# A change to a kernel

A Trainium2 kernel in raw Bass for eight cores. Each change is traced through the code before it is run; then its result is given, and at the end why.

## The inputs

From the reference program:

~~~python
kernel_name = 'mk_cond_resid_d2_seqx_r8_51d876'
~~~

The reference program's inputs, by name, type and shape, before any split over the cores:

~~~text
x: float32 [8, 128, 256]
cond_2048: float32 [8, 256]
L0_cond_Wq: float32 [128, 128]
L0_cond_Wo: float32 [128, 128]
L1_cond_ada_w: float32 [256, 1536]
L1_cond_ada_b: float32 [1536]
L1_cond_qkv_w: float32 [256, 6144]
L1_cond_qkv_b: float32 [6144]
L1_cond_out_w: float32 [2048, 256]
L1_cond_out_b: float32 [256]
L1_cond_ffn_w1: float32 [256, 1024]
L1_cond_ffn_b1: float32 [1024]
L1_cond_ffn_w2: float32 [1024, 256]
L1_cond_ffn_b2: float32 [256]
~~~

## The kernel

This version passes the check below.

~~~python
from contextlib import ExitStack
import concourse.bass as bass
from concourse import mybir
F32 = mybir.dt.float32
F32R = mybir.dt.float32r
ALU = mybir.AluOpType
ACT = mybir.ActivationFunctionType
AX = mybir.AxisListType
P = 128
CORES = 8
T = 256
D = 128
NH0, DK = 8, 16
NH1, DH = 16, 128
DIM, INNER, MLP = T, NH1 * DH, 4 * T
KT = DIM // P
NEG = 1e30
LN_EPS = 1e-6
HEAD_ROWS = 32
MASK_ROW = DK
MAX_ROW = DK + 1
TILES = 2
TILE_HEADS = NH0 // TILES
HALF_SCALE1 = float(DH) ** -0.25
ROW = 32
ROWS = P // ROW
PAIRS = NH1 // 2
HPG = 4
GROUPS = NH1 // HPG
MB = MLP // P
AT = 4
V_STEPS = (0, 3, 5)
V_RAW, V_RING = 3, 2
SPLIT_MB = MB - 2
FIRST_BUSY, LN_BUSY = 6, (2, 1)
X_IN, W_REP, ROLES = 0, T, T + TILES * P
FRONT = ROLES + 4
MASK, TEMB, ADA_B, QKV_B, B1 = 0, T, T + 2, T + 14, T + 62
TABLE = T + 70
def row_roles():
    import numpy as np
    t = np.zeros((P, 4), np.float32)
    for j in range(TILE_HEADS):
        o = j * HEAD_ROWS
        t[o:o + DK, 0] = DK ** -0.5
        t[o + MASK_ROW] = NEG, -NEG, 1.0, 1.0
        t[o + MAX_ROW] = 0.0, 1.0, 0.0, 1.0
    return t
def build_program(nc, front, table, rows, wo_t, ada_w, w_qk, w_v, w_out, w_1, w_2, out):
    ctx = ExitStack()
    with ctx:
        def sb(name, shape, dt=F32):
            return ctx.enter_context(nc.sbuf_tensor(name, shape, dt))
        semaphores = {}
        def s(name):
            if name not in semaphores:
                semaphores[name] = ctx.enter_context(nc.semaphore("s_" + name))
            return semaphores[name]
        head = sb("head", [P, FRONT])
        x_in = head[:, X_IN:X_IN + T]
        w_rep = head[:, W_REP:ROLES].rearrange("p (g n) -> p g n", g=TILES)
        w_q = head[:, W_REP:ROLES].rearrange("p (h r) -> p h r", r=HEAD_ROWS)[:, :, 0:DK]
        role = head[:, ROLES:ROLES + 4]
        tab = sb("tab", [P, TABLE])
        mask_bc = tab[:, MASK:MASK + T]
        row_b = sb("row_b", [P, 2, P])
        temb = tab[:, TEMB:TEMB + KT]
        qkv_b = tab[:, QKV_B:QKV_B + 3 * NH1]
        ident = sb("ident", [P, P])
        ada = sb("ada", [P, 3, KT, 2 * DIM])
        temb_wide = sb("temb_wide", [P, KT, ROW])
        mod_rows = sb("mod_rows", [P, 2, P])
        gate_rows = sb("gate_rows", [P, 2, P])
        mod = sb("mod", [P, 8])
        mod_b = sb("mod_b", [P, 8])
        gate_bc = sb("gate_bc", [P, 2, DIM])
        epsilon = sb("epsilon", [P, 1])
        stats = sb("stats", [P, 2, 6])
        moments = sb("moments", [P, 2, 2])
        power = sb("power", [P, 1])
        variance = sb("variance", [P, 2])
        rstd = sb("rstd", [P, 2])
        w_o = sb("w_o", [P, 2, 2, P])
        ones_c = sb("ones_c", [P, 2, 32])
        ones = nc.const_aps.tensor(1.0, [P, P], F32)
        left = sb("left", [P, TILES, T])
        right = sb("right", [P, TILES, T])
        key_mask = sb("key_mask", [P, T])
        left_max = sb("left_max", [P, TILES, T])
        max_cols = sb("max_cols", [P, TILES, 2, P])
        v_cols = sb("v_cols", [P, 2, NH0, 2, 32])
        inv_sum0 = sb("inv_sum0", [P, 2, P])
        context0 = sb("context0", [P, 2, P])
        xm = sb("xm", [P, DIM])
        exp0 = sb("exp0", [P, NH0, 2, T])
        w1 = exp0[:, 0:4, :, :].rearrange("p h k t -> p (h k t)").rearrange("p (k n) -> p k n", k=KT)
        w2 = exp0[:, 4:8, :, :].rearrange("p h k t -> p (h k t)").rearrange("p (m n) -> p m n", m=MB)
        wqk = sb("wqk", [P, PAIRS, KT, 4, DH])
        wv = sb("wv", [P, V_RAW, KT, HPG * DH])
        wv_h = sb("wv_h", [P, V_RING, KT, HPG * DH], F32R)
        wv_l = sb("wv_l", [P, V_RING, KT, HPG * DH], F32R)
        wo = sb("wo", [P, GROUPS, HPG, DIM])
        x1_h = sb("x1_h", [P, KT, D], F32R)
        x1_l = sb("x1_l", [P, KT, D], F32R)
        w2_h = sb("w2_h", [P, MB, DIM], F32R)
        w2_l = sb("w2_l", [P, MB, DIM], F32R)
        qk = sb("qk", [P, 2, 4, D])
        v_sb = sb("v_sb", [P, 2, HPG * DH])
        nmax1 = sb("nmax1", [P, 2, 2])
        qk_b = sb("qk_b", [P, 2 * NH1])
        sum1 = sb("sum1", [P, 2, 2])
        inv1 = sb("inv1", [P, 2, 2])
        x2 = sb("x2", [P, DIM])
        warm = sb("warm", [P, 4])
        xn = sb("xn", [P, DIM])
        x1 = sb("x1", [P, KT, D])
        x2_t = sb("x2_t", [P, KT, D])
        result = sb("result", [P, DIM])
        prob = sb("prob", [P, 2, 2, D])
        prob_t = sb("prob_t", [P, 2, 2 * D])
        at = sb("at", [P, AT, 2, D])
        x_gate = sb("x_gate", [P, DIM])
        x_base = sb("x_base", [P, DIM])
        hidden = sb("hidden", [P, MB, D])
        hidden_h = sb("hidden_h", [P, MB, D], F32R)
        hidden_l = sb("hidden_l", [P, MB, D], F32R)
        psum = ctx.enter_context(nc.psum_tensor("psum", [P, 8, 512], F32))
        banks = [psum[:, i, :] for i in range(8)]
        bank_z, bank_values, bank_warm = banks[4:6], banks[6], banks[7]
        bank_out0, bank_sums, bank_context = banks[0], (banks[1], banks[3]), (banks[2], banks[4])
        bank_rows, bank_mod, bank_gates = (banks[6], banks[3], banks[6]), (banks[6], banks[5]), [banks[i] for i in (3, 5, 7, 2)]
        bank_x1 = (banks[4], banks[1])
        bank_qk = (banks[6], banks[1])
        bank_v = banks[2]
        bank_s = banks[3:5]
        bank_t, bank_o = (banks[5], banks[6]), banks[7]
        bank_a = [banks[0]] * (PAIRS - 2) + [banks[1], banks[2]]
        bank_x2 = banks[3:5]
        bank_h = [banks[i] for i in (6, 1, 2, 5)]
        bank_f = banks[0]
        def three(pe, dst, ah, al, bh, bl, start, stop):
            pe.matmul(dst, al, bh, start=start, stop=False)
            pe.matmul(dst, ah, bl, start=False, stop=False)
            return pe.matmul(dst, ah, bh, start=False, stop=stop)
        def ln_moments(dve, l, src, ready, count):
            dve.wait_ge(ready, count)
            dve.bn_stats(stats[:, l, :], src).then_inc(s(f"ln_sums{l}"), 1)
            dve.wait_ge(s(f"ln_sums{l}"), 1)
            dve.bn_aggr(moments[:, l, :], stats[:, l, :]).then_inc(s(f"ln_moments{l}"), 1)
        def ln_rstd(pool, l):
            pool.wait_ge(s(f"ln_moments{l}"), 1)
            if l == 0:
                pool.wait_ge(s("powers"), 2)
            pool.tensor_tensor(variance[:, l:l + 1], moments[:, l, 1:2], epsilon[:, :], ALU.add).then_inc(s(f"ln_variance{l}"), 1)
            pool.wait_ge(s(f"ln_variance{l}"), 1)
            pool.tensor_tensor(rstd[:, l:l + 1], variance[:, l:l + 1], power[:, :], ALU.pow).then_inc(s(f"ln_rstd{l}"), 1)
        def ln_normal(dve, l, src):
            dve.wait_ge(s(f"ln_rstd{l}"), 1)
            for k in range(KT):
                half = slice(k * P, (k + 1) * P)
                dve.tensor_scalar(xn[:, half], src[:, half], moments[:, l, 0:1], rstd[:, l:l + 1],
                                  ALU.subtract, ALU.mult).then_inc(s(f"ln_normal{l}"), 1)
        def ln_turn(pe, l, bank):
            for k in range(KT):
                pe.wait_ge(s(f"ln_normal{l}"), k + 1)
                pe.transpose(bank[k][:, 0:P], xn[:, k * P:(k + 1) * P], ident[:, :]).then_inc(s(f"ln_turned{l}"), 1)
        def ln_modulate_act(act, l, k, bank, dst):
            act.wait_ge(s("modulation"), l + 1)
            act.wait_ge(s(f"ln_turned{l}"), k + 1)
            act.activation(dst[:, k, :], bank[k][:, 0:P], ACT.Identity, bias=mod[:, 4 * l + k:4 * l + k + 1],
                           scale=mod[:, 4 * l + 2 + k:4 * l + 3 + k]).then_inc(s(f"ln_modulated{l}_{k}"), 1)
        def ln_modulate_dve(dve, l, k, bank, dst):
            dve.wait_ge(s("modulation"), l + 1)
            dve.wait_ge(s(f"ln_turned{l}"), k + 1)
            dve.tensor_scalar(dst[:, k, :], bank[k][:, 0:P], mod[:, 4 * l + 2 + k:4 * l + 3 + k], mod[:, 4 * l + k:4 * l + k + 1],
                              ALU.mult, ALU.add).then_inc(s(f"ln_modulated{l}_{k}"), 1)
        blk = ctx.enter_context(nc.Block())
        @blk.sync
        def _(sp):
            def load_ada(part):
                sp.dma_start(ada[:, part, :, :].rearrange("p k n -> p (k n)"), ada_w[part]).then_inc(s(f"ld_ada{part}"), 16)
            def load_qk(p):
                sp.dma_start(wqk[:, p, :, :, :].rearrange("p k w n -> p (k w n)"), w_qk[p])\
                  .then_inc(s(f"ld_qk{p}"), 16)
            def load_chunk(what, g):
                if what == "v" and g >= V_RAW:
                    sp.wait_ge(s("wv_split"), 2 * (g - V_RAW + 1))
                dst = (wv[:, g % V_RAW, :, :] if what == "v" else wo[:, g, :, :]).rearrange("p a n -> p (a n)")
                sp.dma_start(dst, (w_v if what == "v" else w_out)[g]).then_inc(s(f"ld_{what}{g}"), 16)
            sp.dma_start(head[:, :], front).then_inc(s("ld_front"), 16)
            sp.dma_start(tab[:, :], table).then_inc(s("ld_table"), 16)
            sp.wait_ge(s("ld_front"), 16)
            load_ada(0)
            sp.dma_start(w_o[:, :, :, :], wo_t).then_inc(s("ld_w_o"), 16)
            load_qk(0)
            load_ada(1)
            load_qk(1)
            load_chunk("v", 0)
            sp.dma_start(row_b[:, :, :].rearrange("p a n -> p (a n)"), rows).then_inc(s("ld_rows"), 16)
            load_chunk("o", 0)
            load_qk(2)
            load_chunk("v", 1)
            load_qk(3)
            load_chunk("o", 1)
            load_qk(4)
            load_chunk("v", 2)
            load_ada(2)
            sp.wait_ge(s("weighed"), 2)
            sp.wait_ge(s("qk_biased"), 2)
            sp.dma_start(w2.rearrange("p m n -> p (m n)"), w_2).then_inc(s("ld_w2"), 16)
            sp.wait_ge(s("qk_biased"), 3)
            load_qk(5)
            load_chunk("o", 2)
            sp.wait_ge(s("qk_biased"), 4)
            load_qk(6)
            load_chunk("v", 3)
            sp.wait_ge(s("qk_biased"), 5)
            load_qk(7)
            load_chunk("o", 3)
            sp.wait_ge(s("qk_biased"), 6)
            sp.dma_start(w1.rearrange("p k n -> p (k n)"), w_1).then_inc(s("ld_w1"), 16)
            sp.wait_ge(s("result"), 1)
            sp.dma_start(out, result[:, :]).then_inc(s("stored"), 16)
            sp.wait_ge(s("stored"), 16)
        @blk.gpsimd
        def _(pool):
            pool.memset(ident[:, :], 0.0).then_inc(s("zeroed"), 1)
            pool.memset(ones_c[:, :, :], 0.0).then_inc(s("zeroed"), 1)
            pool.wait_ge(s("zeroed"), 2)
            pool.affine_select(out=ident[:, :], in_=ident[:, :], compare_op=ALU.not_equal, fill=1.0, base=0,
                               pattern=[[-1, P]], channel_multiplier=1).then_inc(s("constants"), 1)
            for a in range(2):
                pool.memset(ones_c[:, a, 16 * a:16 * a + 16], 1.0).then_inc(s("constants"), 1)
            pool.memset(max_cols[:, :, :, :], 0.0).then_inc(s("max_columns_zeroed"), 1)
            pool.memset(v_cols[:, :, :, :, :], 0.0).then_inc(s("value_columns_zeroed"), 1)
            pool.memset(epsilon[:, :], LN_EPS).then_inc(s("powers"), 1)
            pool.memset(power[:, :], -0.5).then_inc(s("powers"), 1)
            pool.wait_ge(s("ld_table"), 16)
            for l in range(2):
                last = pool.tensor_scalar(mod_b[:, 4 * l:4 * l + 4], tab[:, ADA_B + 6 * l:ADA_B + 6 * l + 4], 1.0, 0.0,
                                          ALU.mult, ALU.add)
            last.then_inc(s("mod_b_copied"), 1)
            pool.wait_ge(s("mod_b_copied"), 1)
            scales = mod_b[:, :].rearrange("p (l i) -> p l i", l=2)[:, :, 2:4]
            pool.tensor_scalar(scales, scales, 1.0, None, ALU.add).then_inc(s("mod_b"), 1)
            pool.tensor_scalar(temb_wide[:, :, :], temb[:, :].unsqueeze(2).to_broadcast([P, KT, ROW]), 1.0, None, ALU.mult)\
                .then_inc(s("temb_wide"), 1)
            pool.tensor_scalar(qk_b[:, :].rearrange("p (h w) -> p w h", w=2),
                               qkv_b[:, 0:2 * NH1].rearrange("p (w h) -> p w h", w=2), HALF_SCALE1, None, ALU.mult)                .then_inc(s("qk_bias"), 1)
            pool.wait_ge(s("rows_read"), 2)
            pool.tensor_tensor(gate_rows[:, 1, :], gate_rows[:, 0, :], row_b[:, 1, :], ALU.mult).then_inc(s("gate_bias_rows"), 1)
            def wv_low(g):
                for k in range(KT):
                    pool.wait_ge(s("wv_high"), 2 * g + k + 1)
                    pool.tensor_tensor(wv_l[:, g % V_RING, k, :], wv[:, g % V_RAW, k, :], wv_h[:, g % V_RING, k, :].bitcast(F32), ALU.subtract)\
                        .then_inc(s("wv_split"), 1)
            def gate_wo(g):
                pool.wait_ge(s(f"ld_o{g}"), 16)
                for i in range(2):
                    two = slice(2 * i, 2 * i + 2)
                    pool.tensor_tensor(wo[:, g, two, :], wo[:, g, two, :],
                                       gate_bc[:, 0, :].unsqueeze(1).to_broadcast([P, 2, DIM]), ALU.mult)\
                        .then_inc(s("weights_gated"), 1)
            def gate_w2(i):
                two = slice(2 * i, 2 * i + 2)
                pool.tensor_tensor(w2[:, two, :], w2[:, two, :], gate_bc[:, 1, :].unsqueeze(1).to_broadcast([P, 2, DIM]),
                                   ALU.mult).then_inc(s("w2_gated"), 1)
            ln_rstd(pool, 0)
            wv_low(0)
            pool.wait_ge(s("gates"), ROWS)
            gate_wo(0)
            wv_low(1)
            gate_wo(1)
            wv_low(2)
            pool.wait_ge(s("ld_w2"), 16)
            for i in range(MB // 2):
                gate_w2(i)
            gate_wo(2)
            wv_low(3)
            gate_wo(3)
            for i in range(SPLIT_MB // 2):
                two = slice(2 * i, 2 * i + 2)
                pool.wait_ge(s("w2_high"), i + 1)
                pool.tensor_tensor(w2_l[:, two, :], w2[:, two, :], w2_h[:, two, :].bitcast(F32), ALU.subtract)\
                    .then_inc(s("w2_split"), 1)
            ln_rstd(pool, 1)
            pool.wait_ge(s("ln_modulated1_0"), 1)
            pool.tensor_tensor(x_base[:, :], x_base[:, :], x2[:, :], ALU.add).then_inc(s("x_base"), 1)
        @blk.tensor
        def _(pe):
            def keep_busy(n, bank):
                for _ in range(n):
                    pe.matmul(bank[:, 0:P], ones, ones, start=True, stop=True)
            def keep_busy_in_strips(n, bank):
                for _ in range(n):
                    for j in range(ROWS):
                        pe.matmul(bank[ROW * j:ROW * (j + 1), 0:P], ones[:, 0:ROW], ones, start=True, stop=True)
            def queries(g):
                if g == 0:
                    pe.wait_ge(s("ld_front"), 16)
                pe.matmul(bank_z[g][:, 0:T], w_rep[:, g, :], x_in[:, :], start=True, stop=True).then_inc(s("queries"), 1)
            def values():
                for k in range(2):
                    mm = pe.matmul(bank_values[:, k * P:(k + 1) * P], x_in[:, k * P:(k + 1) * P], w_q,
                                   start=True, stop=True)
                mm.then_inc(s("values"), 1)
            def scores_qk(g):
                pe.wait_ge(s("left"), g + 1)
                pe.wait_ge(s("right"), g + 1)
                for k in range(2):
                    for j in range(TILE_HEADS):
                        o = HEAD_ROWS * j
                        if g == 1 and k == 0 and j == 2:
                            pe.wait_ge(s("value_columns"), 1)
                        mm = pe.matmul(banks[TILE_HEADS * g + j][:, k * T:(k + 1) * T],
                                       left[o:o + MAX_ROW, g, k * P:(k + 1) * P], right[o:o + MAX_ROW, g, :],
                                       start=True, stop=True)
                        if k == 1:
                            mm.then_inc(s("scores_q"), 1)
            def max_rows(g):
                pe.wait_ge(s("row_max"), TILE_HEADS * (g + 1))
                if g == 0:
                    pe.wait_ge(s("constants"), 3)
                for k in range(2):
                    mm = pe.transpose(banks[TILE_HEADS * g][:, k * P:(k + 1) * P], max_cols[:, g, k, :], ident[:, :])
                mm.then_inc(s("max_rows"), 1)
            def scores_kq(g):
                pe.wait_ge(s("left_with_max"), g + 1)
                for k in range(2):
                    for j in range(TILE_HEADS):
                        o = HEAD_ROWS * j
                        mm = pe.matmul(banks[TILE_HEADS * g + j][:, k * T:(k + 1) * T],
                                       right[o:o + MAX_ROW + 1, g, k * P:(k + 1) * P],
                                       left_max[o:o + MAX_ROW + 1, g, :], start=True, stop=True)
                        if k == 1:
                            mm.then_inc(s("scores_k"), 1)
            def rows_of(part, last=True):
                if part == 0:
                    pe.wait_ge(s("temb_wide"), 1)
                pe.wait_ge(s(f"ld_ada{part}"), 16)
                for k in range(KT):
                    for j in range(ROWS):
                        mm = pe.matmul(bank_rows[part][ROW * j:ROW * (j + 1), 0:P], temb_wide[:, k, :],
                                       ada[:, part, k, j * P:(j + 1) * P], start=(k == 0), stop=(last and k == KT - 1))
                if last:
                    mm.then_inc(s("rows"), 1)
            def gate_rows_of():
                rows_of(1, last=False)
                pe.wait_ge(s("ld_rows"), 16)
                for j in range(ROWS):
                    mm = pe.matmul(bank_rows[1][ROW * j:ROW * (j + 1), 0:P], ones[ROW * j:ROW * j + 1, 0:ROW],
                                   row_b[ROW * j:ROW * j + 1, 0, :], start=False, stop=True)
                mm.then_inc(s("rows"), 1)
            def turn_modulation(l):
                pe.wait_ge(s("rows_read"), 1 if l == 0 else 3)
                pe.transpose(bank_mod[l][:, 0:P], mod_rows[:, l, :], ident[:, :]).then_inc(s("modulation_turned"), 1)
            def spread():
                pe.wait_ge(s("rows_read"), 2)
                pe.wait_ge(s("gate_bias_rows"), 1)
                for a in range(2):
                    for j in range(ROWS):
                        mm = pe.matmul(bank_gates[j][:, a * P:(a + 1) * P], ones[ROW * j:ROW * j + 1, :],
                                       gate_rows[ROW * j:ROW * j + 1, a, :], start=True, stop=True)
                mm.then_inc(s("spread"), 1)
            def weigh(bank, a, k, columns):
                for half in range(2):
                    for j in range(4):
                        h = 4 * a + j
                        mm = pe.matmul(bank[32 * j:32 * j + 32, 0:P], columns(k, h, half),
                                       exp0[:, h, k, half * P:(half + 1) * P],
                                       start=(k == 0 and half == 0), stop=(k == 1 and half == 1))
                return mm
            def sums(a):
                for k in range(2):
                    pe.wait_ge(s("exps"), TILE_HEADS if a == 0 else TILE_HEADS + k + 1)
                    mm = weigh(bank_sums[a], a, k, lambda k, h, half: ones_c[:, half, :])
                mm.then_inc(s("summed"), 1)
            def context(a):
                for k in range(2):
                    mm = weigh(bank_context[a], a, k, lambda k, h, half: v_cols[:, k, h, half, :])
                mm.then_inc(s("weighed"), 1)
            def add_input():
                pe.wait_ge(s("exps"), 1)
                pe.matmul(bank_out0[:, 0:T], ident[:, :], x_in[:, :], start=True, stop=False)
            def project(a):
                pe.wait_ge(s("normalised"), a + 1)
                if a == 0:
                    pe.wait_ge(s("ld_w_o"), 16)
                for half in range(2):
                    mm = pe.matmul(bank_out0[:, half * P:(half + 1) * P], w_o[:, a, half, :], context0[:, a, :],
                                   start=False, stop=(a == 1 and half == 1))
                mm.then_inc(s("projected"), 1)
            def busy_after(h, bank, strips=0):
                pe.wait_ge(s("row_max"), h)
                keep_busy(2 - strips, bank)
                keep_busy_in_strips(strips, bank)
            keep_busy(FIRST_BUSY, bank_warm)
            for g in range(TILES):
                queries(g)
            values()
            scores_qk(0)
            scores_qk(1)
            for h in range(TILE_HEADS - 1):
                busy_after(h + 1, banks[h], (2, 2, 1)[h])
            max_rows(0)
            keep_busy(2, banks[1])
            scores_kq(0)
            busy_after(TILE_HEADS + 2, banks[TILE_HEADS + 1])
            max_rows(1)
            add_input()
            scores_kq(1)
            sums(0)
            context(0)
            sums(1)
            context(1)
            project(0)
            project(1)
            rows_of(0)
            gate_rows_of()
            turn_modulation(0)
            keep_busy(1, bank_warm)
            ln_turn(pe, 0, bank_x1)
            spread()
            def project_qk(p):
                pe.wait_ge(s(f"ld_qk{p}"), 16)
                if p >= 2:
                    pe.wait_ge(s("qk_biased"), p - 1)
                for w in range(4):
                    for k in range(KT):
                        mm = pe.matmul(bank_qk[p % 2][:, w * D:(w + 1) * D], wqk[:, p, k, w, :], x1[:, k, :],
                                       start=(k == 0), stop=(k == KT - 1))
                mm.then_inc(s("qk_products"), 1)
            def project_first_qk():
                pe.wait_ge(s("ld_qk0"), 16)
                for k in range(KT):
                    pe.wait_ge(s(f"ln_modulated0_{k}"), 1)
                    for w in range(4):
                        mm = pe.matmul(bank_qk[0][:, w * D:(w + 1) * D], wqk[:, 0, k, w, :], x1[:, k, :],
                                       start=(k == 0 and w == 0), stop=(k == KT - 1 and w == 3))
                mm.then_inc(s("qk_products"), 1)
            def project_v(g):
                if g:
                    pe.wait_ge(s("v_read"), g)
                pe.wait_ge(s("wv_split"), 2 * (g + 1))
                if g == 0:
                    pe.wait_ge(s("x1_split"), 1)
                    pe.wait_ge(s("residuals"), ROWS)
                for k in range(KT):
                    mm = three(pe, bank_v[:, :], x1_h[:, k, :], x1_l[:, k, :], wv_h[:, g % V_RING, k, :],
                               wv_l[:, g % V_RING, k, :], k == 0, k == KT - 1)
                mm.then_inc(s("v_products"), 1)
            def scores(p):
                if p >= 2:
                    pe.wait_ge(s("exps1"), p - 1)
                pe.wait_ge(s("qk_biased"), p + 1)
                if p == 0:
                    pe.wait_ge(s("residuals"), ROWS)
                for a in range(2):
                    mm = pe.matmul(bank_s[p % 2][:, a * D:(a + 1) * D], qk[:, p % 2, 2 * a, :], qk[:, p % 2, 2 * a + 1, :],
                                   start=True, stop=True)
                mm.then_inc(s("scores"), 1)
            def turn(p):
                pe.wait_ge(s("probs"), p + 1)
                if 1 <= p < PAIRS - 1:
                    pe.wait_ge(s("probs_t"), p)
                for a in range(2):
                    mm = pe.transpose(bank_t[p // (PAIRS - 1)][:, a * D:(a + 1) * D], prob[:, p % 2, a, :], ident[:, :])
                mm.then_inc(s("probs_turned"), 1)
            def attend(p):
                pe.wait_ge(s("probs_t"), p + 1)
                pe.wait_ge(s("v_read"), p // 2 + 1)
                if p == 0:
                    pe.wait_ge(s("layer0_kept"), 1)
                if 0 < p < PAIRS - 2:
                    pe.wait_ge(s("attention"), p)
                for a in range(2):
                    j = 2 * (p % 2) + a
                    mm = pe.matmul(bank_a[p][:, a * D:(a + 1) * D], v_sb[:, (p // 2) % 2, j * DH:(j + 1) * DH],
                                   prob_t[:, p % 2, a * D:(a + 1) * D], start=True, stop=True)
                mm.then_inc(s("attended"), 1)
            def out_project(p):
                pe.wait_ge(s("attention"), p + 1)
                pe.wait_ge(s("weights_gated"), p + 1)
                for a in range(2):
                    mm = pe.matmul(bank_o[:, 0:DIM], at[:, p % AT, a, :], wo[:, p // 2, 2 * (p % 2) + a, :],
                                   start=(p == 0 and a == 0), stop=(p == PAIRS - 1 and a == 1))
                mm.then_inc(s("out_products"), 1)
            project_first_qk()
            project_qk(1)
            scores(0)
            project_v(0)
            scores(1)
            for p in range(PAIRS - 2):
                project_qk(p + 2)
                turn(p)
                if p in V_STEPS:
                    project_v(1 + V_STEPS.index(p))
                else:
                    out_project(p - 1 - sum(v < p for v in V_STEPS[1:]))
                attend(p)
                scores(p + 2)
            turn(PAIRS - 2)
            out_project(PAIRS - 5)
            attend(PAIRS - 2)
            out_project(PAIRS - 4)
            turn(PAIRS - 1)
            out_project(PAIRS - 3)
            attend(PAIRS - 1)
            out_project(PAIRS - 2)
            out_project(PAIRS - 1)
            rows_of(2)
            turn_modulation(1)
            keep_busy(LN_BUSY[0], bank_h[1])
            ln_turn(pe, 1, bank_x2)
            keep_busy(LN_BUSY[1], bank_h[1])
            def first_ffn_in():
                pe.wait_ge(s("ld_w1"), 16)
                for k in range(KT):
                    pe.wait_ge(s(f"ln_modulated1_{k}"), 1)
                    for m in range(2):
                        mm = pe.matmul(bank_h[m][:, 0:D], w1[:, k, m * P:(m + 1) * P], x2_t[:, k, :],
                                       start=(k == 0), stop=(k == KT - 1))
                        if k == KT - 1:
                            mm.then_inc(s("hidden_products"), 1)
            def ffn_in(m):
                if m >= len(bank_h):
                    pe.wait_ge(s("hidden"), m - len(bank_h) + 1)
                for k in range(KT):
                    mm = pe.matmul(bank_h[m % len(bank_h)][:, 0:D], w1[:, k, m * P:(m + 1) * P], x2_t[:, k, :],
                                   start=(k == 0), stop=(k == KT - 1))
                mm.then_inc(s("hidden_products"), 1)
            def ffn_out(m):
                start, stop = m == 0, m == MB - 1
                if m < SPLIT_MB:
                    pe.wait_ge(s("w2_split"), m // 2 + 1)
                    pe.wait_ge(s("hidden_low"), m + 1)
                    three(pe, bank_f[:, 0:DIM], hidden_h[:, m, :], hidden_l[:, m, :], w2_h[:, m, :], w2_l[:, m, :],
                          start, stop)
                else:
                    pe.wait_ge(s("w2_gated"), m // 2 + 1)
                    pe.wait_ge(s("hidden"), m + 1)
                    mm = pe.matmul(bank_f[:, 0:DIM], hidden[:, m, :], w2[:, m, :], start=start, stop=stop)
                if m == MB - 1:
                    mm.then_inc(s("ffn_products"), 1)
            first_ffn_in()
            ffn_in(2)
            for m in range(MB):
                if m + 3 < MB:
                    ffn_in(m + 3)
                ffn_out(m)
        @blk.scalar
        def _(act):
            act.activation(warm[:, 0:1], ones[:, 0:1], ACT.Exp)
            act.wait_ge(s("ld_front"), 16)
            act.wait_ge(s("ld_table"), 16)
            act.activation(key_mask[:, :], mask_bc[:, :], ACT.Identity, bias=role[:, 1:2], scale=role[:, 0:1])\
               .then_inc(s("key_mask"), 1)
            def exponentials(h):
                act.wait_ge(s("scores_k"), h + 1)
                act.activation(exp0[:, h, :, :].rearrange("p k t -> p (k t)"), banks[h][:, :], ACT.Exp)\
                   .then_inc(s("exps"), 1)
            def value_columns():
                act.wait_ge(s("values"), 1)
                act.wait_ge(s("value_columns_zeroed"), 1)
                v = bank_values[:, 0:2 * P].rearrange("p (k h e) -> p k h e", k=2, h=NH0)
                for half in range(2):
                    for k in range(2):
                        last = act.activation(v_cols[:, k, :, half, 16 * half:16 * half + 16], v[:, k, :, :], ACT.Copy)
                last.then_inc(s("value_columns"), 1)
            value_columns()
            for h in range(TILE_HEADS):
                exponentials(h)
            for k in range(2):
                act.wait_ge(s("scores_k"), NH0)
                act.activation(exp0[:, TILE_HEADS:NH0, k, :], psum[:, TILE_HEADS:NH0, k * T:(k + 1) * T], ACT.Exp)\
                   .then_inc(s("exps"), 1)
            def read_rows(part, dst):
                act.wait_ge(s("rows"), part + 1)
                act.activation(dst, bank_rows[part][:, 0:P], ACT.Copy).then_inc(s("rows_read"), 1)
            for k in range(KT):
                act.wait_ge(s("ld_v0"), 16)
                act.activation(wv_h[:, 0, k, :], wv[:, 0, k, :], ACT.Copy).then_inc(s("wv_high"), 1)
            read_rows(0, mod_rows[:, 0, :])
            read_rows(1, gate_rows[:, 0, :])
            ln_modulate_act(act, 0, 0, bank_x1, x1)
            act.wait_ge(s("ln_normal0"), KT)
            act.activation(xm[:, :], bank_out0[:, 0:T], ACT.Copy).then_inc(s("layer0_kept"), 1)
            act.wait_ge(s("spread"), 1)
            for j in range(ROWS):
                act.activation(gate_bc[:, j // 2, j % 2 * P:(j % 2 + 1) * P], bank_gates[j][:, 0:P], ACT.Copy)\
                   .then_inc(s("gates"), 1)
            def softmax_exp(p):
                act.wait_ge(s("row_max1"), p + 1)
                if p >= 2:
                    act.wait_ge(s("probs_turned"), p - 1)
                    act.wait_ge(s("inverse_sums1"), p - 1)
                for a in range(2):
                    last = act.activation(prob[:, p % 2, a, :], bank_s[p % 2][:, a * D:(a + 1) * D], ACT.Exp,
                                          bias=nmax1[:, p % 2, a:a + 1], scale=1.0, accum_out=sum1[:, p % 2, a:a + 1])
                last.then_inc(s("exps1"), 1)
            def softmax_scale(p):
                act.wait_ge(s("inverse_sums1"), p + 1)
                for a in range(2):
                    last = act.activation(prob[:, p % 2, a, :], prob[:, p % 2, a, :], ACT.Copy, scale=inv1[:, p % 2, a:a + 1])
                last.then_inc(s("probs"), 1)
            def wv_high(g, k):
                act.wait_ge(s(f"ld_v{g}"), 16)
                if g >= V_RING:
                    act.wait_ge(s("v_products"), g - V_RING + 1)
                act.activation(wv_h[:, g % V_RING, k, :], wv[:, g % V_RAW, k, :], ACT.Copy).then_inc(s("wv_high"), 1)
            def w2_high(i):
                act.wait_ge(s("w2_gated"), i + 1)
                act.activation(w2_h[:, 2 * i:2 * i + 2, :], w2[:, 2 * i:2 * i + 2, :], ACT.Copy).then_inc(s("w2_high"), 1)
            def values_out(g):
                act.wait_ge(s("v_products"), g + 1)
                if g >= 2:
                    act.wait_ge(s("attended"), 2 * (g - 1))
                act.activation(v_sb[:, g % 2, :], bank_v[:, :], ACT.Copy).then_inc(s("v_read"), 1)
            def probs_out(p):
                act.wait_ge(s("probs_turned"), p + 1)
                if p >= 2:
                    act.wait_ge(s("attended"), p - 1)
                act.activation(prob_t[:, p % 2, :], bank_t[p // (PAIRS - 1)][:, 0:2 * D], ACT.Copy).then_inc(s("probs_t"), 1)
            wv_high(1, 0)
            wv_high(1, 1)
            softmax_exp(0)
            softmax_scale(0)
            values_out(0)
            softmax_exp(1)
            softmax_scale(1)
            for p in range(PAIRS - 2):
                probs_out(p)
                if p in V_STEPS:
                    values_out(1 + V_STEPS.index(p))
                if p in (0, 4):
                    for k in range(KT):
                        wv_high(2 + p // 4, k)
                if p == 2:
                    w2_high(0)
                    w2_high(1)
                if p == 3:
                    w2_high(2)
                if p == PAIRS - 3:
                    probs_out(PAIRS - 2)
                softmax_exp(p + 2)
                softmax_scale(p + 2)
            probs_out(PAIRS - 1)
            act.activation(warm[:, 1:2], nmax1[:, 0, 0:1], ACT.Gelu)
            read_rows(2, mod_rows[:, 1, :])
            ln_modulate_act(act, 1, 1, bank_x2, x2_t)
            for m in range(MB):
                act.wait_ge(s("hidden_products"), m + 1)
                act.activation(hidden[:, m, :], bank_h[m % len(bank_h)][:, 0:D], ACT.Gelu,
                               bias=tab[:, B1 + m:B1 + m + 1], scale=1.0).then_inc(s("hidden"), 1)
        @blk.vector
        def _(dve):
            def left_operand(g):
                dve.wait_ge(s("queries"), g + 1)
                dve.scalar_tensor_tensor(left[:, g, :], bank_z[g][:, 0:T], role[:, 2:3], mask_bc[:, :], ALU.add, ALU.mult)\
                   .then_inc(s("left"), 1)
            def right_operand(g):
                if g == 0:
                    dve.wait_ge(s("key_mask"), 1)
                dve.scalar_tensor_tensor(right[:, g, :], bank_z[g][:, 0:T], role[:, 3:4], key_mask[:, :], ALU.add, ALU.mult)\
                   .then_inc(s("right"), 1)
            def row_max(h):
                g, j = divmod(h, TILE_HEADS)
                if h == 0:
                    dve.wait_ge(s("max_columns_zeroed"), 1)
                dve.wait_ge(s("scores_q"), h + 1)
                dve.tensor_reduce(max_cols[:, g, :, HEAD_ROWS * j + MAX_ROW],
                                  banks[h][:, :].rearrange("p (k t) -> p k t", k=2), AX.X, ALU.max, negate=True)\
                   .then_inc(s("row_max"), 1)
            def left_with_max(g):
                dve.wait_ge(s("max_rows"), g + 1)
                dve.tensor_tensor(left_max[:, g, :], banks[TILE_HEADS * g][:, 0:T], left[:, g, :], ALU.add)\
                   .then_inc(s("left_with_max"), 1)
            def divide(a):
                dve.wait_ge(s("summed"), a + 1)
                dve.reciprocal(inv_sum0[:, a, :], bank_sums[a][:, 0:P]).then_inc(s("inverse_sums"), 1)
                dve.wait_ge(s("inverse_sums"), a + 1)
                dve.wait_ge(s("weighed"), a + 1)
                dve.tensor_tensor(context0[:, a, :], bank_context[a][:, 0:P], inv_sum0[:, a, :], ALU.mult)\
                   .then_inc(s("normalised"), 1)
            def modulation(l):
                dve.wait_ge(s("modulation_turned"), l + 1)
                if l == 0:
                    dve.wait_ge(s("mod_b"), 1)
                dve.tensor_tensor(mod[:, 4 * l:4 * l + 4], bank_mod[l][:, 0:P].rearrange("p (j r) -> p j r", j=ROWS)[:, :, 0],
                                  mod_b[:, 4 * l:4 * l + 4], ALU.add).then_inc(s("modulation"), 1)
            dve.wait_ge(s("ld_table"), 16)
            for g in range(TILES):
                left_operand(g)
                right_operand(g)
            for h in range(TILE_HEADS + 1):
                row_max(h)
            left_with_max(0)
            for h in range(TILE_HEADS + 1, NH0):
                row_max(h)
            left_with_max(1)
            divide(0)
            divide(1)
            ln_moments(dve, 0, bank_out0[:, 0:T], s("projected"), 2)
            ln_normal(dve, 0, bank_out0)
            modulation(0)
            ln_modulate_dve(dve, 0, 1, bank_x1, x1)
            def qk_biased(p):
                dve.wait_ge(s("qk_products"), p + 1)
                if p >= 2:
                    dve.wait_ge(s("scores"), p - 1)
                if p == 0:
                    dve.wait_ge(s("qk_bias"), 1)
                dve.scalar_tensor_tensor(qk[:, p % 2, :, :], bank_qk[p % 2][:, :].rearrange("p (w n) -> p w n", w=4), HALF_SCALE1,
                                         qk_b[:, 4 * p:4 * p + 4].unsqueeze(2).to_broadcast([P, 4, D]), ALU.mult, ALU.add)                   .then_inc(s("qk_biased"), 1)
            def softmax_max(p):
                dve.wait_ge(s("scores"), p + 1)
                if p >= 2:
                    dve.wait_ge(s("exps1"), p - 1)
                dve.tensor_reduce(nmax1[:, p % 2, :], bank_s[p % 2][:, 0:2 * D].rearrange("p (a t) -> p a t", a=2),
                                  AX.X, ALU.max, negate=True).then_inc(s("row_max1"), 1)
            def softmax_divide(p):
                dve.wait_ge(s("exps1"), p + 1)
                if p >= 2:
                    dve.wait_ge(s("probs"), p - 1)
                dve.reciprocal(inv1[:, p % 2, :], sum1[:, p % 2, :]).then_inc(s("inverse_sums1"), 1)
            def attention_biased(p):
                dve.wait_ge(s("attended"), p + 1)
                if p >= AT:
                    dve.wait_ge(s("out_products"), p - AT + 1)
                dve.tensor_tensor(at[:, p % AT, :, :], bank_a[p][:, 0:2 * D].rearrange("p (a n) -> p a n", a=2),
                                  qkv_b[:, 2 * NH1 + 2 * p:2 * NH1 + 2 * p + 2].unsqueeze(2).to_broadcast([P, 2, D]),
                                  ALU.add).then_inc(s("attention"), 1)
            def residuals():
                dve.wait_ge(s("layer0_kept"), 1)
                for j in range(ROWS):
                    half = slice(j % 2 * P, (j % 2 + 1) * P)
                    dve.wait_ge(s("gates"), j + 1)
                    dve.tensor_tensor((x_gate if j < 2 else x_base)[:, half], bank_gates[j][:, P:2 * P], xm[:, half], ALU.add)\
                       .then_inc(s("residuals"), 1)
            dve.wait_ge(s("ln_modulated0_0"), 1)
            dve.wait_ge(s("ln_modulated0_1"), 1)
            dve.tensor_copy(x1_h[:, :, :], x1[:, :, :]).then_inc(s("x1_high"), 1)
            dve.wait_ge(s("x1_high"), 1)
            dve.tensor_tensor(x1_l[:, :, :], x1[:, :, :], x1_h[:, :, :].bitcast(F32), ALU.subtract).then_inc(s("x1_split"), 1)
            qk_biased(0)
            residuals()
            qk_biased(1)
            softmax_max(0)
            softmax_divide(0)
            softmax_max(1)
            softmax_divide(1)
            qk_biased(2)
            for p in range(PAIRS - 2):
                if p:
                    qk_biased(p + 2)
                softmax_max(p + 2)
                attention_biased(p)
                softmax_divide(p + 2)
            attention_biased(PAIRS - 2)
            attention_biased(PAIRS - 1)
            dve.wait_ge(s("out_products"), PAIRS)
            dve.tensor_tensor(x2[:, :], bank_o[:, 0:DIM], x_gate[:, :], ALU.add).then_inc(s("attention_out"), 1)
            ln_moments(dve, 1, x2[:, :], s("attention_out"), 1)
            modulation(1)
            ln_normal(dve, 1, x2)
            ln_modulate_dve(dve, 1, 0, bank_x2, x2_t)
            for m in range(SPLIT_MB):
                dve.wait_ge(s("hidden"), m + 1)
                dve.tensor_copy(hidden_h[:, m, :], hidden[:, m, :]).then_inc(s("hidden_high"), 1)
                dve.wait_ge(s("hidden_high"), m + 1)
                dve.tensor_tensor(hidden_l[:, m, :], hidden[:, m, :], hidden_h[:, m, :].bitcast(F32), ALU.subtract)\
                   .then_inc(s("hidden_low"), 1)
            dve.wait_ge(s("ffn_products"), 1)
            dve.wait_ge(s("x_base"), 1)
            dve.tensor_tensor(result[:, :], bank_f[:, 0:DIM], x_base[:, :], ALU.add).then_inc(s("result"), 1)
def lay_out(inputs):
    import numpy as np
    c = np.ascontiguousarray
    i = {k: np.asarray(v) for k, v in inputs.items()}
    wq_t = i["L0_cond_Wq"].T
    rep = np.zeros((P, NH0, HEAD_ROWS), np.float32)
    rep[:, :, 0:DK] = wq_t.reshape(P, NH0, DK)
    wo_t = np.zeros((4, 2, DK, 2, 2, D), np.float32)
    for half in range(2):
        wo_t[:, half, :, :, half, :] = i["L0_cond_Wo"].T.reshape(2, 4, DK, D).transpose(1, 2, 0, 3)
    ada_w = i["L1_cond_ada_w"].reshape(KT, P, 6, DIM)[:, :, [0, 1, 2, 5, 3, 4]].reshape(KT, P, 3, 2 * DIM).transpose(2, 1, 0, 3)
    ada_w = ada_w.reshape(3, P, KT * 2 * DIM)
    qkv = i["L1_cond_qkv_w"].reshape(KT, P, 3, NH1, DH)
    w_qk = qkv[:, :, 0:2].reshape(KT, P, 2, PAIRS, 2, DH).transpose(3, 1, 0, 4, 2, 5).reshape(PAIRS, P, KT * 4 * DH)
    w_v = qkv[:, :, 2].reshape(KT, P, GROUPS, HPG * DH).transpose(2, 1, 0, 3).reshape(GROUPS, P, KT * HPG * DH)
    w_out = i["L1_cond_out_w"].reshape(GROUPS, HPG, DH, DIM).transpose(0, 2, 1, 3).reshape(GROUPS, P, HPG * DIM)
    shared = {
        "wo_t": wo_t.reshape(P, 2, 2, D),
        "ada_w": c(ada_w),
        "w_qk": c(w_qk), "w_v": c(w_v), "w_out": c(w_out),
        "w_1": c(i["L1_cond_ffn_w1"].reshape(KT, P, MLP).transpose(1, 0, 2).reshape(P, KT * MLP)),
        "w_2": c(i["L1_cond_ffn_w2"].reshape(MB, P, DIM).transpose(1, 0, 2).reshape(P, MB * DIM)),
        "rows": c(np.repeat(np.concatenate([i["L1_cond_ada_b"][2 * DIM:3 * DIM], i["L1_cond_ada_b"][5 * DIM:6 * DIM],
                                            i["L1_cond_out_b"], i["L1_cond_ffn_b2"]])
                            .reshape(2, ROWS, P).transpose(1, 0, 2).reshape(ROWS, 2 * P), ROW, axis=0)),
    }
    cores = []
    for b in range(CORES):
        front = np.concatenate([i["x"][b], rep.reshape(P, TILES * P), row_roles()], axis=1)
        table = np.concatenate([
            np.broadcast_to(i["cond_2048"][b], (P, T)), i["cond_2048"][b].reshape(KT, P).T,
            i["L1_cond_ada_b"].reshape(12, P).T, i["L1_cond_qkv_b"].reshape(3 * NH1, DH).T,
            i["L1_cond_ffn_b1"].reshape(MB, P).T], axis=1)
        cores.append({"front": c(front), "table": c(table), **shared})
    return cores
def kernel(**inputs):
    import numpy as np
    import concourse.bacc as bacc
    from concourse.bass_utils import run_bass_kernel_spmd
    nc = bacc.Bacc("TRN2", target_bir_lowering=False, num_devices=CORES)
    cores = lay_out(inputs)
    aps = {n: nc.dram_tensor(n + "_dram", a.shape, mybir.dt.from_np(a.dtype), kind="ExternalInput").ap()
           for n, a in cores[0].items()}
    aps["out"] = nc.dram_tensor("out_dram", (D, DIM), F32, kind="ExternalOutput").ap()
    build_program(nc, **aps)
    result = run_bass_kernel_spmd(nc, [{n + "_dram": a for n, a in core.items()} for core in cores],
                                  core_ids=list(range(CORES)))
    return np.stack([result.results[b]["out_dram"] for b in range(CORES)])
~~~

## The check

Each version is built for the chip and then run in the instruction-level simulator with its race detector on. The run must end, and the outputs must be finite and agree with the reference within bounds. A version can fail by a data race, a semaphore race, a deadlock, NaN or inf, wrong values, a read of memory that it has not written, or a refusal by the build. The simulator fills memory that was never written with NaN and refuses most reads of bytes that still belong to an earlier tile.

## Change 1, to the kernel above

~~~diff
--- before.py
+++ after.py
@@ -128,7 +128,7 @@
         banks = [psum[:, i, :] for i in range(8)]
         bank_z, bank_values, bank_warm = banks[4:6], banks[6], banks[7]
         bank_out0, bank_sums, bank_context = banks[0], (banks[1], banks[3]), (banks[2], banks[4])
-        bank_rows, bank_mod, bank_gates = (banks[6], banks[3], banks[6]), (banks[6], banks[5]), [banks[i] for i in (3, 5, 7, 2)]
+        bank_rows, bank_mod, bank_gates = (banks[1], banks[6], banks[6]), (banks[5], banks[5]), [banks[i] for i in (3, 5, 7, 2)]
         bank_x1 = (banks[4], banks[1])
         bank_qk = (banks[6], banks[1])
         bank_v = banks[2]
@@ -191,12 +191,12 @@
             sp.dma_start(tab[:, :], table).then_inc(s("ld_table"), 16)
             sp.wait_ge(s("ld_front"), 16)
             load_ada(0)
+            load_ada(1)
             sp.dma_start(w_o[:, :, :, :], wo_t).then_inc(s("ld_w_o"), 16)
+            sp.dma_start(row_b[:, :, :].rearrange("p a n -> p (a n)"), rows).then_inc(s("ld_rows"), 16)
             load_qk(0)
-            load_ada(1)
             load_qk(1)
             load_chunk("v", 0)
-            sp.dma_start(row_b[:, :, :].rearrange("p a n -> p (a n)"), rows).then_inc(s("ld_rows"), 16)
             load_chunk("o", 0)
             load_qk(2)
             load_chunk("v", 1)
@@ -247,7 +247,10 @@
                 .then_inc(s("temb_wide"), 1)
             pool.tensor_scalar(qk_b[:, :].rearrange("p (h w) -> p w h", w=2),
                                qkv_b[:, 0:2 * NH1].rearrange("p (w h) -> p w h", w=2), HALF_SCALE1, None, ALU.mult)                .then_inc(s("qk_bias"), 1)
+            pool.wait_ge(s("ld_rows"), 16)
             pool.wait_ge(s("rows_read"), 2)
+            pool.tensor_tensor(gate_rows[:, 0, :], gate_rows[:, 0, :], row_b[:, 0, :], ALU.add).then_inc(s("gate_bias_rows"), 1)
+            pool.wait_ge(s("gate_bias_rows"), 1)
             pool.tensor_tensor(gate_rows[:, 1, :], gate_rows[:, 0, :], row_b[:, 1, :], ALU.mult).then_inc(s("gate_bias_rows"), 1)
             def wv_low(g):
                 for k in range(KT):
@@ -326,6 +329,7 @@
                 mm.then_inc(s("max_rows"), 1)
             def scores_kq(g):
                 pe.wait_ge(s("left_with_max"), g + 1)
+                pe.wait_ge(s("rows_read"), g + 1)
                 for k in range(2):
                     for j in range(TILE_HEADS):
                         o = HEAD_ROWS * j
@@ -334,29 +338,25 @@
                                        left_max[o:o + MAX_ROW + 1, g, :], start=True, stop=True)
                         if k == 1:
                             mm.then_inc(s("scores_k"), 1)
-            def rows_of(part, last=True):
+            def rows_of(part):
                 if part == 0:
                     pe.wait_ge(s("temb_wide"), 1)
+                if part < 2:
+                    pe.wait_ge(s("row_max"), (2, 7)[part])
                 pe.wait_ge(s(f"ld_ada{part}"), 16)
                 for k in range(KT):
                     for j in range(ROWS):
                         mm = pe.matmul(bank_rows[part][ROW * j:ROW * (j + 1), 0:P], temb_wide[:, k, :],
-                                       ada[:, part, k, j * P:(j + 1) * P], start=(k == 0), stop=(last and k == KT - 1))
-                if last:
-                    mm.then_inc(s("rows"), 1)
-            def gate_rows_of():
-                rows_of(1, last=False)
-                pe.wait_ge(s("ld_rows"), 16)
-                for j in range(ROWS):
-                    mm = pe.matmul(bank_rows[1][ROW * j:ROW * (j + 1), 0:P], ones[ROW * j:ROW * j + 1, 0:ROW],
-                                   row_b[ROW * j:ROW * j + 1, 0, :], start=False, stop=True)
+                                       ada[:, part, k, j * P:(j + 1) * P], start=(k == 0), stop=(k == KT - 1))
                 mm.then_inc(s("rows"), 1)
             def turn_modulation(l):
+                if l == 0:
+                    pe.wait_ge(s("row_max"), 6)
                 pe.wait_ge(s("rows_read"), 1 if l == 0 else 3)
                 pe.transpose(bank_mod[l][:, 0:P], mod_rows[:, l, :], ident[:, :]).then_inc(s("modulation_turned"), 1)
             def spread():
                 pe.wait_ge(s("rows_read"), 2)
-                pe.wait_ge(s("gate_bias_rows"), 1)
+                pe.wait_ge(s("gate_bias_rows"), 2)
                 for a in range(2):
                     for j in range(ROWS):
                         mm = pe.matmul(bank_gates[j][:, a * P:(a + 1) * P], ones[ROW * j:ROW * j + 1, :],
@@ -400,12 +400,14 @@
             values()
             scores_qk(0)
             scores_qk(1)
-            for h in range(TILE_HEADS - 1):
-                busy_after(h + 1, banks[h], (2, 2, 1)[h])
+            busy_after(1, banks[0], 2)
+            rows_of(0)
+            busy_after(3, banks[2], 2)
             max_rows(0)
-            keep_busy(2, banks[1])
+            keep_busy(2, banks[3])
             scores_kq(0)
-            busy_after(TILE_HEADS + 2, banks[TILE_HEADS + 1])
+            turn_modulation(0)
+            rows_of(1)
             max_rows(1)
             add_input()
             scores_kq(1)
@@ -415,12 +417,9 @@
             context(1)
             project(0)
             project(1)
-            rows_of(0)
-            gate_rows_of()
-            turn_modulation(0)
-            keep_busy(1, bank_warm)
+            spread()
+            keep_busy(2, bank_qk[0])
             ln_turn(pe, 0, bank_x1)
-            spread()
             def project_qk(p):
                 pe.wait_ge(s(f"ld_qk{p}"), 16)
                 if p >= 2:
@@ -567,28 +566,30 @@
                     for k in range(2):
                         last = act.activation(v_cols[:, k, :, half, 16 * half:16 * half + 16], v[:, k, :, :], ACT.Copy)
                 last.then_inc(s("value_columns"), 1)
+            def read_rows(part, dst):
+                act.wait_ge(s("rows"), part + 1)
+                act.activation(dst, bank_rows[part][:, 0:P], ACT.Copy).then_inc(s("rows_read"), 1)
             value_columns()
-            for h in range(TILE_HEADS):
-                exponentials(h)
+            read_rows(0, mod_rows[:, 0, :])
+            exponentials(0)
+            exponentials(1)
+            read_rows(1, gate_rows[:, 0, :])
+            exponentials(2)
+            exponentials(3)
             for k in range(2):
                 act.wait_ge(s("scores_k"), NH0)
                 act.activation(exp0[:, TILE_HEADS:NH0, k, :], psum[:, TILE_HEADS:NH0, k * T:(k + 1) * T], ACT.Exp)\
                    .then_inc(s("exps"), 1)
-            def read_rows(part, dst):
-                act.wait_ge(s("rows"), part + 1)
-                act.activation(dst, bank_rows[part][:, 0:P], ACT.Copy).then_inc(s("rows_read"), 1)
             for k in range(KT):
                 act.wait_ge(s("ld_v0"), 16)
                 act.activation(wv_h[:, 0, k, :], wv[:, 0, k, :], ACT.Copy).then_inc(s("wv_high"), 1)
-            read_rows(0, mod_rows[:, 0, :])
-            read_rows(1, gate_rows[:, 0, :])
-            ln_modulate_act(act, 0, 0, bank_x1, x1)
-            act.wait_ge(s("ln_normal0"), KT)
+            act.wait_ge(s("ln_sums0"), 1)
             act.activation(xm[:, :], bank_out0[:, 0:T], ACT.Copy).then_inc(s("layer0_kept"), 1)
             act.wait_ge(s("spread"), 1)
             for j in range(ROWS):
                 act.activation(gate_bc[:, j // 2, j % 2 * P:(j % 2 + 1) * P], bank_gates[j][:, 0:P], ACT.Copy)\
                    .then_inc(s("gates"), 1)
+            ln_modulate_act(act, 0, 0, bank_x1, x1)
             def softmax_exp(p):
                 act.wait_ge(s("row_max1"), p + 1)
                 if p >= 2:
@@ -697,12 +698,13 @@
             left_with_max(0)
             for h in range(TILE_HEADS + 1, NH0):
                 row_max(h)
+            modulation(0)
             left_with_max(1)
             divide(0)
             divide(1)
             ln_moments(dve, 0, bank_out0[:, 0:T], s("projected"), 2)
-            ln_normal(dve, 0, bank_out0)
-            modulation(0)
+            dve.wait_ge(s("layer0_kept"), 1)
+            ln_normal(dve, 0, xm)
             ln_modulate_dve(dve, 0, 1, bank_x1, x1)
             def qk_biased(p):
                 dve.wait_ge(s("qk_products"), p + 1)
~~~

### Trace

1. The hunks in order.
- `bank_rows` becomes banks (1, 6, 6) and `bank_mod` (5, 5).
- SP: `load_ada(1)` and the `row_b` load move earlier.
- Pool: adds an `ld_rows` wait and an in-place add on `gate_rows[:, 0, :]`. `gate_bias_rows` now reaches 2.
- PE `scores_kq`: new wait `rows_read >= g + 1`.
- PE `rows_of`: loses `last`, gains `row_max` waits (2, 7). `gate_rows_of` is removed. `turn_modulation(0)` waits `row_max >= 6`, and `spread` waits `gate_bias_rows >= 2`.
- PE order: `rows_of(0)`, `turn_modulation(0)` and `rows_of(1)` move among the layer 0 scores. `spread` precedes `ln_turn`, and filler goes to bank 6.
- ACT: `read_rows` moves up, the `xm` copy waits `ln_sums0`, and `ln_modulate_act` follows the gates.
- DVE: `modulation(0)` comes before `left_with_max(1)`, and `ln_normal` reads `xm`.

2. Bank 1, `rows_of(0)`. Before it, bank 1 holds head 1's scores, read by `row_max(1)`. `pe.wait_ge(s("row_max"), (2, 7)[part])` asks for 2, so heads 0 and 1 are read. The matmuls then write four 32-partition strips, columns 0:128, and `rows` becomes 1. ACT's `read_rows(0)` reads bank 1 after `rows >= 1`. The next bank 1 writer is `scores_kq(0)`, j=1, and its `rows_read >= 1` is met only by that read. In between, PE touches bank 2 (after `row_max >= 3`), bank 0 (after 4) and bank 3, whose head 3 was read at `row_max` 4. Closed.

3. Bank 5, `turn_modulation(0)`. The earlier content is head 5's scores. `row_max >= 6` means heads 0..5 have been read, and `rows_read >= 1` gives `mod_rows[:, 0, :]`, all 128 partitions. `ident` is ready, since `max_rows(0)` already waited `constants >= 3`. DVE `modulation(0)` reads bank 5 after `modulation_turned >= 1`. Could `scores_kq(1)`, j=1, overwrite bank 5 before that read? It waits `left_with_max >= 2`, and DVE issues `modulation(0)` before `left_with_max(1)`. The Trainium skill states that the VectorE queue is strict FIFO and that an op does not start until the previous op's pipe empties, so the second increment follows the bank 5 read. That page warns about same-engine read-after-write, but this case is a read followed by another engine's write. Closed by DVE order.

4. Bank 6, `rows_of(1)`. Its users in order are values, head 6's scores, the rows, then the second scores. `row_max >= 7` covers head 6, and the values were read before the scores by `value_columns >= 1`. ACT `read_rows(1)` waits `rows >= 2`, and `scores_kq(1)` waits `rows_read >= 2` before writing bank 6. While ACT reads bank 6, PE writes bank 4 (`max_rows(1)`, after `row_max >= 8`) and bank 0 (`add_input`), and DVE reads banks 7, 5 and 4. No bank is shared by two engines without a wait.

5. Does this ordering deadlock?
- PE: `rows_of(0)` needs DVE heads 0 and 1, Pool's `temb_wide` (which waits only on Pool and `ld_table`), and a load that waits only on `ld_front`.
- ACT: after `value_columns`, it blocks on `rows` 1, then on `scores_k` 1 and 2, then on `rows` 2. PE produces these in that order.
- DVE: heads 0..4, `left_with_max(0)` (needs `max_rows` 1), heads 5..7, `modulation(0)` (needs `turn_modulation(0)`), `left_with_max(1)` (needs `max_rows` 2). PE has `max_rows(0)`, `scores_kq(0)`, `turn_modulation(0)`, `rows_of(1)`, `max_rows(1)`.
- `row_max` 6 and 7 need only `max_rows(0)`, issued earlier, and head scores already issued.
- ACT reaches `read_rows(1)` after exponentials 0 and 1, which need only `scores_kq(0)`.
No cycle.

6. Gate bias. Formerly a matmul added `row_b[ROW * j, 0, :]` into all 32 rows of strip j. `lay_out` builds `rows` with `np.repeat(..., ROW, axis=0)`, so `row_b[32j + r, 0, :]` is the same row for every r. The elementwise add over [128, 128] gives the same sum. Pool waits `ld_rows` and `rows_read >= 2`; the add raises `gate_bias_rows` to 1, Pool waits for 1, and the product uses the biased gate and raises it to 2. Both operands are SBUF, legal for GpSimd. `spread` waits for 2, the value after both writes, and only Pool increments this semaphore. The rows group now stops at k=1 with `stop=True`, so no open accumulation remains.

7. `spread` before `ln_turn`. It writes banks 3, 5, 7 and 2.
- Bank 3 held sums 1 and bank 2 context 0. `project(1)` waited `normalised >= 2`, after both DVE reads.
- Banks 5 and 7 were read by the two wide exponentials, and `sums(1)` waited `exps >= 6`.
- The filler in bank 6 has the same cover, and `project_first_qk` begins with `start=True` at k=0, w=0, which clears the bank's bits.
- `ln_turn` writes banks 4 and 1, last read by `divide`.
Closed.

8. `xm`. DVE `bn_stats` reads bank 0 after `projected >= 2`. ACT copies bank 0 after `ln_sums0 >= 1`, so the two reads do not overlap in one bank. DVE then waits `layer0_kept >= 1` before `ln_normal(dve, 0, xm)`, so `xm` is written before its read. Statistics still come from the same values. `attend(0)` writes bank 0 after `layer0_kept >= 1`; `ln_normal` no longer reads it. Closed.

9. ACT after the copy. It waits `spread`, then reads four gate banks, then runs `ln_modulate_act(0, 0)`. PE's `spread` needs only Pool and rows, not ACT's later work, and `ln_turn` needs DVE, which needs `layer0_kept`, already issued. Residuals still wait `gates >= j + 1` per bank, so ACT and DVE do not read one gate bank together. `ln_modulate_dve` reads bank 1 and `project_first_qk` waits `ln_modulated0_1`, before `project_qk(1)` writes bank 1. No cycle and no overlap.

10. Remaining places.
- The moved loads have fresh destinations and their own semaphores.
- `rows_of(2)` skips the new wait because `part < 2` is false, and still uses bank 6. `turn_modulation(1)` still uses bank 5 with `rows_read >= 3`.
- `read_rows` is defined before its first call, and no call to `gate_rows_of` or `last=` remains.
- `exps` counts still go 4, then 5 and 6.

11. Weighing. No fault was found. The riskiest access is the overwrite of bank 5 by `scores_kq(1)` after `modulation(0)`, which is ordered only through `left_with_max(1)` on DVE's in-order queue. The next is bank 6, closed by `pe.wait_ge(s("rows_read"), g + 1)`. The forecast is that the version passes.

Verdict before the run: it passes the check (chance of passing: 90 in 100).

### Result

The version passed the check. It also gave the right result on a Trainium2 chip.

## Why change 1 passed

A near version failed with a data race:

~~~text
PsumBankConflict: PSUM bank conflict (core 0): Activation READ(psum) and the earlier DVE READ(psum) both use PSUM bank 0, partitions 0-31, and nothing orders them: the earlier instruction is DVE instruction #20 and engine Activation is only synchronized with DVE instructions through #19.
Prior Instruction I-907 : DVE BNStats wait:S[s_projected]>=2 out=[dt.float32@stats_set:[[12, 128], [1, 6]]] in=[dt.float32@psum_set:[[4096, 128], [1, 256]]]  update:S[s_ln_sums0]++1
[cut]
~~~

From that version to this one:

~~~diff
--- before.py
+++ after.py
@@ -584,5 +584,5 @@
                 act.wait_ge(s("ld_v0"), 16)
                 act.activation(wv_h[:, 0, k, :], wv[:, 0, k, :], ACT.Copy).then_inc(s("wv_high"), 1)
-            act.wait_ge(s("projected"), 2)
+            act.wait_ge(s("ln_sums0"), 1)
             act.activation(xm[:, :], bank_out0[:, 0:T], ACT.Copy).then_inc(s("layer0_kept"), 1)
             act.wait_ge(s("spread"), 1)
@@ -704,5 +704,6 @@
             divide(1)
             ln_moments(dve, 0, bank_out0[:, 0:T], s("projected"), 2)
-            ln_normal(dve, 0, bank_out0)
+            dve.wait_ge(s("layer0_kept"), 1)
+            ln_normal(dve, 0, xm)
             ln_modulate_dve(dve, 0, 1, bank_x1, x1)
             def qk_biased(p):
~~~

The place most easily broken is bank 0 once the projection is done. DVE `bn_stats` reads `bank_out0[:, 0:T]`, and the change moves ACT's copy into `xm` forward, from after `ln_normal0` to beside that read. The PSUM page of the Trainium skill states that any two of TensorE, ScalarE and VectorE on one bank and quadrant at once collide, reads against reads included.

Two lines keep them apart. `act.wait_ge(s("ln_sums0"), 1)` starts the copy only after the increment attached to `bn_stats`. `dve.wait_ge(s("layer0_kept"), 1)` with `ln_normal(dve, 0, xm)` makes DVE normalise from SBUF after the copy, so DVE does not return to bank 0 for layer 0.

The near version had ACT wait `projected >= 2`, the same condition that releases `bn_stats`. Its message names that pair: an Activation read of bank 0 against DVE `BNStats`, which waits `S[s_projected]>=2` and updates `s_ln_sums0`, with ACT synchronised only through DVE #19. There `ln_normal` also read `bank_out0` with no wait on the copy; the printed part of the message does not report that pair. The kernel before the change was covered by `act.wait_ge(s("ln_normal0"), KT)`, which followed all three DVE reads: `bn_stats` and the two halves of `ln_normal`.

The trace in hindsight. The forecast was right. Step 8 decided it: the copy waits for `ln_sums0`, and DVE waits for `layer0_kept` before reading `xm`. Step 11 ranked bank 5 and then bank 6 as riskiest and did not list bank 0, where the near version broke.

No phrase of step 8 is false: `attend(0)` does wait for `layer0_kept >= 1`, and `ln_normal` no longer reads bank 0. Step 3 overstates one premise. The VectorE page adds that a next op which is not held starts before the previous pipe is empty, and by that page's rule `left_with_max(1)` is not held behind `modulation(0)`, since all their operands start at partition 0. The step's conclusion, that DVE's in-order queue covers bank 5, stands with the pass.

The pass, in the simulator and on the chip, settles the doubts about bank 5, bank 6 and deadlock for the orders that ran.

To carry over. When a PSUM read moves to another point on its engine, check that it is ordered against the other engines' reads of that bank as well as their writes: two readers released by the same semaphore count are not ordered with each other.
